# A change to a kernel

A Trainium2 kernel in raw Bass. Each change is traced through the code before it is run; then its result is given, and at the end why.

## The inputs

From the reference program:

~~~python
kernel_name = 'mk_vit_tower_postln_d1_tok_img768_r4_76e0e3'
~~~

The reference program's inputs, by name, type and shape:

~~~text
x: float32 [64, 3, 112, 112]
L0_tok_W: float32 [192, 768]
L0_attn_w_attn: float32 [192, 576]
L0_attn_b_attn: float32 [576]
L0_attn_w_proj: float32 [192, 192]
L0_attn_b_proj: float32 [192]
L0_attn_rel_emb: float32 [511, 16]
L0_ffn_Wg: float32 [8, 192]
L0_ffn_bg: float32 [8]
L0_ffn_Wqkv: float32 [576, 192]
L0_ffn_bqkv: float32 [576]
L0_ffn_Wproj: float32 [192, 192]
L0_ffn_bproj: float32 [192]
L0_ffn_A: float32 [8, 16, 192]
L0_ffn_ba: float32 [8, 16]
L0_ffn_Bm: float32 [8, 576, 16]
L0_ffn_bb: float32 [8, 576]
~~~

## The kernel

This version passes the check below.

~~~python
from contextlib import ExitStack
import concourse.bass as bass
from concourse import mybir
F32 = mybir.dt.float32
BF16 = mybir.dt.bfloat16
U32 = mybir.dt.uint32
ALU = mybir.AluOpType
ACT = mybir.ActivationFunctionType
AX = mybir.AxisListType
S = 49
T = 2 * S
TILES = 32
TOK = TILES * T
NB = 128
BLOCKS = (TOK + NB - 1) // NB
E = 192
C = 96
H = 12
KX = 6
NE = 8
R = 16
ER = NE * R
PB = 64
PP = PB + S
HB = 3
HB2 = 8
TAIL = 64 + S + 1
RING = 6 * T
LEAD = 8
XS = 5
OS = 3
VR = 6
VB = 4
SCALE = 0.25
LORA_SCALE = 2.0
EPS = 1e-5
NEG = -1e30
POS = 4 * NB
V0 = 384
def first_token(b):
    return NB * b
def tokens(b):
    return min(NB, TOK - NB * b)
def last_tile(b):
    return (NB * b + tokens(b) - 1) // T
def first_use(b):
    return max(0, -(-(NB * b - T + 1) // T))
def block_of(t):
    return (T * t + T - 1) // NB
CHAINS = [(1, t) for t in range(LEAD)]
for j in range(TILES - LEAD):
    CHAINS += [(2, j), (1, LEAD + j)]
CHAINS += [(2, j) for j in range(TILES - LEAD, TILES)]
SLOT1 = [CHAINS.index((1, t)) for t in range(TILES)]
SLOT2 = [CHAINS.index((2, t)) for t in range(TILES)]
def by_slot(slots):
    return lambda n: [b for b in range(BLOCKS) if slots[b] == n]
START = [SLOT1[first_use(b)] for b in range(BLOCKS)]
DONE1 = [SLOT1[last_tile(b)] + (b == BLOCKS - 1) for b in range(BLOCKS)]
DONE2 = [SLOT2[last_tile(b)] + (b == BLOCKS - 1) for b in range(BLOCKS)]
FIRST = -3
SLOTS = max(DONE2) + 3
WORK = {n: 0.0 for n in range(-9, SLOTS)}
for n in range(len(CHAINS)):
    WORK[n] += 4
    WORK[n + 1] += 7
for b in range(BLOCKS):
    for n, work in ((DONE1[b] + 2, 4), (DONE1[b] + 3, 5), (DONE1[b] + 4, 2), (DONE2[b] + 2, 4)):
        WORK[n] += work
EMBED = [max(FIRST, n - 3) for n in START]
QKV1 = [max(FIRST + 1, n - 2) for n in START]
QKV2 = [max(DONE1[b] + 5, SLOT2[first_use(b)] - 2) for b in range(BLOCKS)]
PRODUCTS = ((EMBED, 13), (QKV1, 14), (QKV2, 19))
for slots, work in PRODUCTS:
    for n in slots:
        WORK[n] += work
def window(slots, b):
    if slots is EMBED:
        first, last = max(FIRST, START[b] - 8, QKV1[b] - 4), max(FIRST, QKV1[b] - 1)
    elif slots is QKV1:
        first, last = max(FIRST + 1, START[b] - 5, EMBED[b] + 1), max(FIRST + 1, START[b] - 2)
    else:
        first, last = DONE1[b] + 5, max(DONE1[b] + 5, SLOT2[first_use(b)] - 2)
    first, last = max([first] + slots[b - 1:b]), min([last] + slots[b + 1:b + 2])
    apart = [n for n in range(first, last + 1) if n not in slots[:b] + slots[b + 1:]]
    return apart or range(first, last + 1)
for _ in range(40):
    for slots, work in PRODUCTS:
        for b in range(BLOCKS):
            open_slots = window(slots, b)
            WORK[slots[b]] -= work
            slots[b] = min(open_slots, key=lambda n: (WORK[n], abs(n - slots[b])))
            WORK[slots[b]] += work
embeds = by_slot(EMBED)
turns = by_slot(QKV1)
out1 = by_slot([n + 2 for n in DONE1])
turns1 = by_slot([n + 3 for n in DONE1])
routers = by_slot([n + 4 for n in DONE1])
qkv2s = by_slot(QKV2)
out2 = by_slot([n + 2 for n in DONE2])
def moves(t):
    found = []
    for s in range(2):
        at = 0
        while at < S:
            b, row = divmod(T * t + S * s + at, NB)
            k = min(NB - row, S - at)
            found.append((b, row, s, at, k))
            at += k
    return found
def moved(t):
    return 32 * sum(len(moves(u)) for u in range(t % VB, t + 1, VB))
def tiles_from(n, slots):
    return [t for t in range(TILES) if slots[block_of(t)] == n]
def attention(n):
    return CHAINS[n] if 0 <= n < len(CHAINS) else (0, 0)
def pieces(b):
    slot, n = first_token(b) % RING, tokens(b)
    head = min(n, RING - slot)
    return [(slot, 0, head)] + ([(0, head, n - head)] if n > head else [])
def build(nc, x, tok_w, w1a_in, w1b_in, pos_in, const_in, p1_in, lora_in, w2_in, b2_in, p2_in, out):
    with ExitStack() as ctx:
        def sb(name, shape, dt=F32):
            return ctx.enter_context(nc.sbuf_tensor(name, shape, dt))
        def sem(name):
            return ctx.enter_context(nc.semaphore(name))
        ps = ctx.enter_context(nc.psum_tensor("ps", [128, 8, 512], F32))
        const = sb("const", [128, 266])
        ident = const[:, 0:128]
        ident2 = const[:, 128:256]
        kmask = const[0:64, 256:258]
        iota8 = const[:, 258:266]
        ident2_bf = sb("ident2_bf", [128, 128], BF16)
        causal = sb("causal", [128, 6 * S], BF16)
        eps_col = sb("eps_col", [128, 1])
        xs = sb("xs", [128, XS, KX, NB])
        tokw = sb("tokw", [128, KX, E])
        w1a = sb("w1a", [128, 3 * E])
        w1b = sb("w1b", [128, 3 * E])
        p1 = sb("p1", [C + 1, 2, E])
        lora = sb("lora", [C + 1, 2, ER + NE])
        w2 = sb("w2", [C + 1 + NE, 2, 3 * E])
        b2 = sb("b2", [ER, 3 * E])
        p2 = sb("p2", [C + 1, 2, E])
        h = sb("h", [128, BLOCKS, E])
        ht0 = sb("ht0", [128, HB, NB])
        tail = sb("tail", [128, TOK])
        yt = sb("yt", [C + 1, 2, TOK])
        h1t = sb("h1t", [C + 1 + NE, 2, HB2, NB])
        hwt = sb("hwt", [ER, HB2, NB])
        class Layer:
            def __init__(self, n):
                self.q = sb(f"q{n}", [64, 3, RING])
                self.k = sb(f"k{n}", [64, 3, RING])
                self.kbd = [sb(f"kbd{n}_{u}", [64, 2, 3, T]) for u in range(2)]
                self.vrow = [sb(f"vrow{n}_{u}", [128, E]) for u in range(VR)]
                self.vbd = [sb(f"vbd{n}_{u}", [PP, 2, E]) for u in range(VB)]
                self.res = [sb(f"res{n}_{u}", [128, E]) for u in range(2)]
                self.st = sb(f"st{n}", [128, 6])
                self.pad = sb(f"pad{n}", [1, 1])
                self.mv = sb(f"mv{n}", [128, BLOCKS, 2])
                self.lnv = sb(f"lnv{n}", [128, BLOCKS])
                self.rstd = sb(f"rstd{n}", [128, BLOCKS])
                self.shift = sb(f"shift{n}", [128, BLOCKS])
                self.qk_done = sem(f"qk_done{n}")
                self.qk_ready = sem(f"qk_ready{n}")
                self.kbd_ready = sem(f"kbd_ready{n}")
                self.v_done = sem(f"v_done{n}")
                self.v_rows = sem(f"v_rows{n}")
                self.v_ready = [sem(f"v_ready{n}_{u}") for u in range(VB)]
                self.proj_done = sem(f"proj_done{n}")
                self.res_ready = sem(f"res_ready{n}")
                self.st_ready = sem(f"st_ready{n}")
                self.mv_ready = sem(f"mv_ready{n}")
                self.lnv_ready = sem(f"lnv_ready{n}")
                self.rstd_ready = sem(f"rstd_ready{n}")
                self.shift_ready = sem(f"shift_ready{n}")
                self.ln_ready = sem(f"ln_ready{n}")
        L1 = Layer(1)
        L2 = Layer(2)
        probs = [sb(f"probs{u}", [PP, H, 64]) for u in range(2)]
        pt = [sb(f"pt{u}", [PP, 6, PP]) for u in range(2)]
        mx = sb("mx", [PP, H])
        psum = sb("psum", [PP, H])
        rsum = sb("rsum", [PP, H])
        o_sb = [sb(f"o{u}", [128, E]) for u in range(OS)]
        nmax = sb("nmax", [128, BLOCKS])
        ex = sb("ex", [128, NE])
        esum = sb("esum", [128, 1])
        resum = sb("resum", [128, 1])
        top8 = sb("top8", [128, 8])
        idx8 = sb("idx8", [128, 8], U32)
        en = sb("en", [128, NE])
        pick0 = sb("pick0", [128, NE])
        pick1 = sb("pick1", [128, NE])
        comb = sb("comb", [128, 1 + NE])
        hw = sb("hw", [128, ER])
        scores_done = sem("scores_done")
        mx_ready = sem("mx_ready")
        sub_ready = sem("sub_ready")
        exp_ready = sem("exp_ready")
        sum_ready = sem("sum_ready")
        rsum_ready = sem("rsum_ready")
        p_ready = sem("p_ready")
        ptr_done = [sem(f"ptr_done{u}") for u in range(2)]
        pt_ready = [sem(f"pt_ready{u}") for u in range(2)]
        pv_done = sem("pv_done")
        yt_ready = sem("yt_ready")
        emb_done = sem("emb_done")
        h_ready = sem("h_ready")
        htr_done = sem("htr_done")
        ht_ready = sem("ht_ready")
        h1tr_done = sem("h1tr_done")
        h1t_ready = sem("h1t_ready")
        route_done = sem("route_done")
        nmax_ready = sem("nmax_ready")
        ex_ready = sem("ex_ready")
        router_step = sem("router_step")
        hw_ready = sem("hw_ready")
        hwtr_done = sem("hwtr_done")
        hwt_ready = sem("hwt_ready")
        x0_loaded = [sem(f"x0_loaded{u}") for u in range(3)]
        tokw_loaded = [sem(f"tokw_loaded{u}") for u in range(3)]
        x_loaded = [sem(f"x_loaded{u}") for u in range(XS)]
        const_loaded = sem("const_loaded")
        w1a_loaded = sem("w1a_loaded")
        w1b_loaded = sem("w1b_loaded")
        pos_loaded = [sem(f"pos_loaded{u}") for u in range(2)]
        p1_loaded = sem("p1_loaded")
        lora_loaded = sem("lora_loaded")
        w2_loaded = sem("w2_loaded")
        b2_loaded = sem("b2_loaded")
        p2_loaded = sem("p2_loaded")
        out_stored = [sem(f"out_stored{u}") for u in range(OS)]
        pool_step = sem("pool_step")
        masks_ready = sem("masks_ready")
        ones_ready = sem("ones_ready")
        zeros_ready = sem("zeros_ready")
        block = ctx.enter_context(nc.Block())
        @block.sync
        def _(sp):
            def load_x(b):
                sp.dma_start(xs[:, b % XS], x[b]).then_inc(x_loaded[b % XS], 16)
            for u in range(3):
                sp.dma_start(xs[:, 0, 2 * u:2 * u + 2], x[0, :, 2 * u:2 * u + 2]).then_inc(x0_loaded[u], 16)
            load_x(1)
            sp.dma_start(w1a[:], w1a_in).then_inc(w1a_loaded, 16)
            sp.dma_start(w1b[:], w1b_in).then_inc(w1b_loaded, 16)
            sp.dma_start(tail[64:128, 0:POS], pos_in[:, 0:POS]).then_inc(pos_loaded[0], 16)
            load_x(2)
            load_x(3)
            sp.dma_start(p1[:], p1_in).then_inc(p1_loaded, 16)
            sp.dma_start(tail[64:128, POS:TOK], pos_in[:, POS:TOK]).then_inc(pos_loaded[1], 16)
            sp.dma_start(lora[:], lora_in).then_inc(lora_loaded, 16)
            load_x(4)
            sp.dma_start(w2[:], w2_in).then_inc(w2_loaded, 16)
            sp.dma_start(b2[:], b2_in).then_inc(b2_loaded, 16)
            sp.dma_start(p2[:], p2_in).then_inc(p2_loaded, 16)
            def place_values(L, t, slot_of):
                sp.wait_ge(L.v_rows, block_of(t) + 1)
                if t >= VB:
                    sp.wait_ge(pv_done, slot_of[t - VB] + 1)
                for b, row, s, at, k in moves(t):
                    for e in range(2):
                        sp.dma_start(L.vbd[t % VB][e * PB + at:e * PB + at + k, s, e * C:(e + 1) * C],
                                     L.vrow[b % VR][row:row + k, e * C:(e + 1) * C]).then_inc(L.v_ready[t % VB], 16)
            sp.wait_ge(zeros_ready, 2)
            for n in range(FIRST, SLOTS):
                for b in embeds(n):
                    if b + XS < BLOCKS:
                        sp.wait_ge(emb_done, b + 1)
                        load_x(b + XS)
                for t in tiles_from(n - 1, QKV1):
                    place_values(L1, t, SLOT1)
                for t in tiles_from(n - 1, QKV2):
                    place_values(L2, t, SLOT2)
                for b in out2(n):
                    k = tokens(b)
                    sp.wait_ge(L2.ln_ready, b + 1)
                    sp.dma_start(out[first_token(b):first_token(b) + k], o_sb[b % OS][0:k]
                                 ).then_inc(out_stored[b % OS], 16)
            for u in range(OS):
                sp.wait_ge(out_stored[u], 16 * len(range(u, BLOCKS, OS)))
        @block.gpsimd
        def _(pool):
            nc.gpsimd.memset(causal[:], 0.0).then_inc(pool_step, 1)
            pool.wait_ge(pool_step, 1)
            cz = causal[:].rearrange("p (h j) -> p h j", h=6)
            for p0 in (0, PB):
                nc.gpsimd.affine_select(out=cz[p0:p0 + 64], in_=cz[p0:p0 + 64], compare_op=ALU.is_ge, fill=NEG,
                                        base=0, pattern=[[0, 6], [-1, S]], channel_multiplier=1
                                        ).then_inc(pool_step, 1)
            pool.wait_ge(pool_step, 3)
            nc.gpsimd.memset(eps_col[:], EPS)
            pool.wait_ge(const_loaded, 16)
            nc.gpsimd.tensor_copy(ident2_bf[:], ident2).then_inc(masks_ready, 1)
            def block_diagonal(n):
                layer, t = attention(n)
                if not layer:
                    return
                L, slot_of = (L1, SLOT1) if layer == 1 else (L2, SLOT2)
                pool.wait_ge(L.qk_ready, block_of(t) + 1)
                if t >= 2:
                    pool.wait_ge(scores_done, slot_of[t - 2] + 1)
                at = T * t % RING
                for e in range(2):
                    last = nc.gpsimd.tensor_scalar(L.kbd[t % 2][:, e], L.k[:, :, at:at + T], kmask[:, e:e + 1], 1.0,
                                                   ALU.mult, ALU.mult)
                last.then_inc(L.kbd_ready, 1)
            def normalise(L, b, to):
                k = tokens(b)
                pool.wait_ge(L.rstd_ready, b + 1)
                nc.gpsimd.tensor_scalar(L.shift[0:k, b:b + 1], L.mv[0:k, b, 0:1], L.rstd[0:k, b:b + 1], -1.0,
                                        ALU.mult, ALU.mult).then_inc(L.shift_ready, 1)
                pool.wait_ge(L.shift_ready, b + 1)
                nc.gpsimd.tensor_scalar(to, L.res[b % 2][0:k], L.rstd[0:k, b:b + 1], L.shift[0:k, b:b + 1],
                                        ALU.mult, ALU.add).then_inc(L.ln_ready, 1)
            block_diagonal(0)
            block_diagonal(1)
            for n in range(SLOTS):
                for b in out1(n):
                    normalise(L1, b, h[0:tokens(b), b, :])
                for b in out2(n):
                    if b >= OS:
                        pool.wait_ge(out_stored[b % OS], 16 * (b // OS))
                    normalise(L2, b, o_sb[b % OS][0:tokens(b)])
                block_diagonal(n + 2)
        @block.tensor
        def _(pe):
            def embed(b, free):
                k = tokens(b)
                if free:
                    pe.wait_ge(*free)
                if b > 0:
                    pe.wait_ge(x_loaded[b % XS], 16 * ((b - 1) // XS + 1 if b % XS == 0 else b // XS + 1))
                for m in range(KX):
                    if b == 0 and m % 2 == 0:
                        pe.wait_ge(x0_loaded[m // 2], 16)
                        pe.wait_ge(tokw_loaded[m // 2], 16)
                    last = nc.tensor.matmul(ps[0:k, 5, 0:E], xs[:, b % XS, m, 0:k], tokw[:, m, :],
                                            start=(m == 0), stop=(m == KX - 1))
                last.then_inc(emb_done, 1)
                return h_ready, b + 1
            def transpose_h(b, free):
                k = tokens(b)
                if free:
                    pe.wait_ge(*free)
                pe.wait_ge(h_ready, b + 1)
                if b == 0:
                    pe.wait_ge(const_loaded, 16)
                nc.tensor.transpose(ps[:, 6, 0:k], h[0:k, b, 0:128], ident[0:k, 0:k])
                nc.tensor.transpose(ps[0:64, 6, 128:128 + k], h[0:k, b, 128:E], ident[0:k, 0:k]
                                    ).then_inc(htr_done, 1)
                return ht_ready, b + 1
            def project_qk1(b, free):
                k, lo = tokens(b), first_token(b)
                if free:
                    pe.wait_ge(*free)
                for m in range(3):
                    nc.tensor.matmul(ps[:, 4, m * NB:m * NB + k], w1a[:, m * 128:(m + 1) * 128],
                                     ht0[:, b % HB, 0:k], start=True, stop=False)
                    last = nc.tensor.matmul(ps[:, 4, m * NB:m * NB + k], w1b[0:TAIL, m * 128:(m + 1) * 128],
                                            tail[0:TAIL, lo:lo + k], start=False, stop=True)
                last.then_inc(L1.qk_done, 1)
                return L1.qk_ready, b + 1
            def project_qk2(b, free):
                k, lo = tokens(b), first_token(b)
                if free:
                    pe.wait_ge(*free)
                for m in range(3):
                    cols = slice(m * 128, (m + 1) * 128)
                    nc.tensor.matmul(ps[:, 4, m * NB:m * NB + k], w2[0:C, 1, cols], h1t[0:C, 1, b % HB2, 0:k],
                                     start=True, stop=False)
                    nc.tensor.matmul(ps[:, 4, m * NB:m * NB + k], w2[:, 0, cols], h1t[:, 0, b % HB2, 0:k],
                                     start=False, stop=False)
                    last = nc.tensor.matmul(ps[:, 4, m * NB:m * NB + k], b2[:, cols], hwt[:, b % HB2, 0:k],
                                            start=False, stop=True)
                last.then_inc(L2.qk_done, 1)
                return L2.qk_ready, b + 1
            def scores(L, t, n):
                if n > 0:
                    pe.wait_ge(sub_ready, n)
                else:
                    pe.wait_ge(masks_ready, 1)
                if L is L1:
                    for half in range(2):
                        rows = slice(64 * half, 64 * half + 64)
                        nc.tensor.matmul(ps[:, half, 0:6 * S], ident2_bf[rows], causal[rows], start=True, stop=False)
                pe.wait_ge(L.kbd_ready, t + 1)
                at = T * t % RING
                for m in range(3):
                    for half in range(2):
                        for s in range(2):
                            last = nc.tensor.matmul(
                                ps[s * PB:s * PB + S, half, m * T:(m + 1) * T],
                                L.q[32 * half:32 * half + 32, m, at + s * S:at + (s + 1) * S],
                                L.kbd[t % 2][32 * half:32 * half + 32, :, m, s * S:(s + 1) * S],
                                start=(L is L2), stop=(L is L2 or m == 2))
                last.then_inc(scores_done, 1)
            def project_v(L, b, parts, free):
                k = tokens(b)
                if free:
                    pe.wait_ge(*free)
                for m, (src, w) in enumerate(parts):
                    last = nc.tensor.matmul(ps[0:k, 6, 0:E], src[:, 0:k], w[:, V0:V0 + E],
                                            start=(m == 0), stop=(m == len(parts) - 1))
                last.then_inc(L.v_done, 1)
                return L.v_rows, b + 1
            def transpose_probs(n):
                pf = probs[n % 2][:].rearrange("p h j -> p (h j)")
                if n > 0:
                    pe.wait_ge(yt_ready, n)
                pe.wait_ge(p_ready, n + 1)
                for half in range(2):
                    for g in range(3):
                        k = (3 * half + g) * 128
                        last = nc.tensor.transpose(ps[0:PP, 2 + half, g * PP:(g + 1) * PP], pf[:, k:k + PP],
                                                   ident[0:PP, 0:PP])
                    last.then_inc(ptr_done[half], 1)
            def weigh_values(L, t, n):
                pe.wait_ge(L.v_ready[t % VB], moved(t))
                values = L.vbd[t % VB][:].rearrange("p s (c g) -> p s c g", g=6)
                for half in range(2):
                    pe.wait_ge(pt_ready[half], n + 1)
                    for s in range(2):
                        for g in range(3):
                            last = nc.tensor.matmul(
                                ps[32 * g:32 * g + 32, 2, half * T + s * S:half * T + (s + 1) * S],
                                values[:, s, :, 3 * half + g],
                                pt[n % 2][:, 3 * half + g, s * PB:s * PB + S], start=True, stop=True)
                last.then_inc(pv_done, 1)
            def out_project(L, w, b, slot_of, free):
                k, lo = tokens(b), first_token(b)
                if free:
                    pe.wait_ge(*free)
                pe.wait_ge(yt_ready, slot_of[last_tile(b)] + 1)
                nc.tensor.matmul(ps[0:k, 5, 0:E], yt[0:C, 1, lo:lo + k], w[0:C, 1, :], start=True, stop=False)
                nc.tensor.matmul(ps[0:k, 5, 0:E], yt[:, 0, lo:lo + k], w[:, 0, :], start=False, stop=True
                                 ).then_inc(L.proj_done, 1)
                return L.res_ready, b + 1
            def transpose_h1(b, free):
                k = tokens(b)
                if free:
                    pe.wait_ge(*free)
                pe.wait_ge(L1.ln_ready, b + 1)
                for c in range(2):
                    last = nc.tensor.transpose(ps[0:C, 4, c * NB:c * NB + k], h[0:k, b, c * C:(c + 1) * C],
                                               ident[0:k, 0:k])
                last.then_inc(h1tr_done, 1)
                return h1t_ready, b + 1
            def route(b):
                k, lo = tokens(b), first_token(b)
                if b > 0:
                    pe.wait_ge(hwt_ready, b)
                pe.wait_ge(h1t_ready, b + 1)
                nc.tensor.matmul(ps[0:k, 7, 0:ER + NE], h1t[0:C, 1, b % HB2, 0:k], lora[0:C, 1, :],
                                 start=True, stop=False)
                nc.tensor.matmul(ps[0:k, 7, 0:ER + NE], h1t[0:C + 1, 0, b % HB2, 0:k], lora[:, 0, :],
                                 start=False, stop=True).then_inc(route_done, 1)
            def transpose_hw(b):
                k = tokens(b)
                pe.wait_ge(hw_ready, b + 1)
                nc.tensor.transpose(ps[0:1 + NE, 7, 128:128 + k], comb[0:k], ident[0:k, 0:k])
                nc.tensor.transpose(ps[0:ER, 7, 0:k], hw[0:k], ident[0:k, 0:k]).then_inc(hwtr_done, 1)
            def values1(b):
                lo = first_token(b)
                return [(ht0[:, b % HB], w1a[:]), (tail[0:TAIL, lo:lo + tokens(b)], w1b[0:TAIL])]
            def values2(b):
                return [(h1t[0:C, 1, b % HB2], w2[0:C, 1, :]), (h1t[:, 0, b % HB2], w2[:, 0, :]),
                        (hwt[:, b % HB2], b2[:])]
            bank4 = None
            bank5 = None
            bank6 = None
            for n in range(FIRST, SLOTS):
                layer, t = attention(n)
                before, u = attention(n - 1)
                if layer == 1:
                    scores(L1, t, n)
                if layer == 2:
                    scores(L2, t, n)
                for b in out1(n):
                    if b == 0:
                        pe.wait_ge(p1_loaded, 16)
                        pe.wait_ge(ones_ready, 1)
                    bank5 = out_project(L1, p1, b, SLOT1, bank5)
                for b in out2(n):
                    if b == 0:
                        pe.wait_ge(p2_loaded, 16)
                    bank5 = out_project(L2, p2, b, SLOT2, bank5)
                for b in turns(n):
                    bank6 = transpose_h(b, bank6)
                if before:
                    if n == 1:
                        pe.wait_ge(zeros_ready, 2)
                    transpose_probs(n - 1)
                for b in turns1(n):
                    bank4 = transpose_h1(b, bank4)
                for b in qkv2s(n):
                    pe.wait_ge(hwt_ready, b + 1)
                    if b == 0:
                        pe.wait_ge(w2_loaded, 16)
                        pe.wait_ge(b2_loaded, 16)
                    bank6 = project_v(L2, b, values2(b), bank6)
                    bank4 = project_qk2(b, bank4)
                for b in turns(n):
                    pe.wait_ge(ht_ready, b + 1)
                    if b == 0:
                        pe.wait_ge(w1a_loaded, 16)
                        pe.wait_ge(w1b_loaded, 16)
                        pe.wait_ge(pos_loaded[0], 16)
                    if first_token(b) + tokens(b) > POS >= first_token(b):
                        pe.wait_ge(pos_loaded[1], 16)
                    bank6 = project_v(L1, b, values1(b), bank6)
                    bank4 = project_qk1(b, bank4)
                for b in embeds(n):
                    bank5 = embed(b, bank5)
                if before == 1:
                    weigh_values(L1, u, n - 1)
                if before == 2:
                    weigh_values(L2, u, n - 1)
                for b in routers(n):
                    transpose_hw(b)
                for b in turns1(n):
                    if b == 0:
                        pe.wait_ge(lora_loaded, 16)
                    route(b)
        @block.scalar
        def _(act):
            nc.scalar.preload_act_table_set("natural_log_exp_and_others")
            for u in range(3):
                act.dma_start(tokw[:, 2 * u:2 * u + 2], tok_w[:, 2 * u:2 * u + 2]).then_inc(tokw_loaded[u], 16)
            act.dma_start(const[:], const_in).then_inc(const_loaded, 16)
            def take_h(b):
                k = tokens(b)
                act.wait_ge(emb_done, b + 1)
                nc.scalar.copy(h[0:k, b, :], ps[0:k, 5, 0:E]).then_inc(h_ready, 1)
            def take_ht(b):
                k, lo = tokens(b), first_token(b)
                act.wait_ge(htr_done, b + 1)
                if b >= HB:
                    act.wait_ge(L1.qk_done, b - HB + 1)
                nc.scalar.copy(ht0[:, b % HB, 0:k], ps[:, 6, 0:k])
                nc.scalar.copy(tail[0:64, lo:lo + k], ps[0:64, 6, 128:128 + k]).then_inc(ht_ready, 1)
            def take_qk(L, b, slot_of):
                act.wait_ge(L.qk_done, b + 1)
                gone = last_tile(b) - RING // T
                if gone >= 0:
                    act.wait_ge(scores_done, slot_of[gone] + 1)
                src = ps[:, 4, 0:3 * NB].rearrange("p (m n) -> p m n", m=3)
                for slot, at, k in pieces(b):
                    nc.scalar.copy(L.k[:, :, slot:slot + k], src[64:128, :, at:at + k])
                for slot, at, k in pieces(b):
                    last = nc.scalar.activation(L.q[:, :, slot:slot + k], src[0:64, :, at:at + k], ACT.Copy,
                                                scale=SCALE)
                last.then_inc(L.qk_ready, 1)
            def exponent(n):
                act.wait_ge(sub_ready, n + 1)
                p = probs[n % 2][:, :, 0:S]
                nc.scalar.activation(p, p, ACT.Exp).then_inc(exp_ready, 1)
            def take_v(L, b, slot_of):
                k = tokens(b)
                act.wait_ge(L.v_done, b + 1)
                if b >= VR:
                    act.wait_ge(pv_done, slot_of[last_tile(b - VR)] + 1)
                nc.scalar.copy(L.vrow[b % VR][0:k], ps[0:k, 6, 0:E]).then_inc(L.v_rows, 1)
            def take_pt(n):
                if n >= 2:
                    act.wait_ge(pv_done, n - 1)
                for half in range(2):
                    act.wait_ge(ptr_done[half], n + 1)
                    nc.scalar.copy(pt[n % 2][:, 3 * half:3 * half + 3, :].rearrange("p g i -> p (g i)"),
                                   ps[0:PP, 2 + half, 0:3 * PP]).then_inc(pt_ready[half], 1)
            def take_y(n, t):
                act.wait_ge(pv_done, n + 1)
                nc.scalar.copy(yt[0:C, :, T * t:T * t + T],
                               ps[0:C, 2, 0:2 * T].rearrange("p (c t) -> p c t", c=2)).then_inc(yt_ready, 1)
            def take_h1(b):
                k, lo = tokens(b), first_token(b)
                act.wait_ge(h1tr_done, b + 1)
                if b >= HB2:
                    act.wait_ge(L2.qk_done, b - HB2 + 1)
                nc.scalar.copy(h1t[0:C, :, b % HB2, 0:k],
                               ps[0:C, 4, 0:2 * NB].rearrange("p (c t) -> p c t", c=2)[:, :, 0:k]
                               ).then_inc(h1t_ready, 1)
            def router_exp(b):
                k = tokens(b)
                act.wait_ge(nmax_ready, b + 1)
                nc.scalar.activation(ex[0:k], ps[0:k, 7, ER:ER + NE], ACT.Exp, bias=nmax[0:k, b:b + 1],
                                     accum_out=esum[0:k, 0:1]).then_inc(ex_ready, 1)
            def take_hw(b):
                k, lo = tokens(b), first_token(b)
                act.wait_ge(hwtr_done, b + 1)
                nc.scalar.copy(h1t[C:C + 1 + NE, 0, b % HB2, 0:k], ps[0:1 + NE, 7, 128:128 + k])
                nc.scalar.copy(hwt[:, b % HB2, 0:k], ps[0:ER, 7, 0:k]).then_inc(hwt_ready, 1)
            def inverse_deviation(L, b):
                k = tokens(b)
                act.wait_ge(L.mv_ready, b + 1)
                nc.scalar.activation(L.lnv[0:k, b:b + 1], L.mv[0:k, b, 1:2], ACT.Ln, bias=eps_col[0:k, 0:1]
                                     ).then_inc(L.lnv_ready, 1)
                act.wait_ge(L.lnv_ready, b + 1)
                nc.scalar.activation(L.rstd[0:k, b:b + 1], L.lnv[0:k, b:b + 1], ACT.Exp, scale=-0.5
                                     ).then_inc(L.rstd_ready, 1)
            for n in range(FIRST, SLOTS):
                layer, t = attention(n)
                before, u = attention(n - 1)
                for b in routers(n):
                    router_exp(b)
                for b in turns(n):
                    take_ht(b)
                if before:
                    take_pt(n - 1)
                for b in turns1(n):
                    take_h1(b)
                if n == 0:
                    act.wait_ge(masks_ready, 1)
                if layer:
                    exponent(n)
                for b in qkv2s(n):
                    take_v(L2, b, SLOT2)
                    take_qk(L2, b, SLOT2)
                for b in out1(n):
                    inverse_deviation(L1, b)
                for b in out2(n):
                    inverse_deviation(L2, b)
                for b in turns(n):
                    take_v(L1, b, SLOT1)
                    take_qk(L1, b, SLOT1)
                for b in embeds(n):
                    take_h(b)
                if before:
                    take_y(n - 1, u)
                for b in routers(n):
                    take_hw(b)
        @block.vector
        def _(dve):
            nc.vector.memset(probs[0][:], 0.0)
            for u in range(VB):
                last = nc.vector.memset(L1.vbd[u][:], 0.0)
            last.then_inc(zeros_ready, 1)
            nc.vector.memset(probs[1][:], 0.0)
            nc.vector.memset(comb[:], 1.0)
            for u in range(VB):
                last = nc.vector.memset(L2.vbd[u][:], 0.0)
            last.then_inc(zeros_ready, 1)
            nc.vector.memset(yt[C:C + 1, 0, :], 1.0)
            nc.vector.memset(h1t[C:C + 1 + NE, 0], 1.0).then_inc(ones_ready, 1)
            dve.wait_ge(zeros_ready, 2)
            dve.wait_ge(const_loaded, 16)
            score_view = ps[0:PP, 0:2, 0:6 * S].rearrange("p b (h j) -> p b h j", j=S)
            def probs_view(n):
                return probs[n % 2][:].rearrange("p (b h) j -> p b h j", b=2)[:, :, :, 0:S]
            def spread(a):
                return a[:].rearrange("p (b h) -> p b h", b=2)[:, :, :, None].to_broadcast([PP, 2, 6, S])
            def largest(n):
                dve.wait_ge(scores_done, n + 1)
                nc.vector.tensor_reduce(mx[:].rearrange("p (b h) -> p b h", b=2), score_view, AX.X, ALU.max
                                        ).then_inc(mx_ready, 1)
            def subtract(n):
                dve.wait_ge(mx_ready, n + 1)
                if n >= 2:
                    dve.wait_ge(ptr_done[1], n - 1)
                nc.vector.tensor_tensor(probs_view(n), score_view, spread(mx), ALU.subtract
                                        ).then_inc(sub_ready, 1)
            def sum_probs(n):
                dve.wait_ge(exp_ready, n + 1)
                nc.vector.tensor_reduce(psum[:].rearrange("p (b h) -> p b h", b=2), probs_view(n), AX.X, ALU.add
                                        ).then_inc(sum_ready, 1)
            def invert_sums(n):
                dve.wait_ge(sum_ready, n + 1)
                nc.vector.reciprocal(rsum[:], psum[:]).then_inc(rsum_ready, 1)
            def scale_probs(n):
                dve.wait_ge(rsum_ready, n + 1)
                nc.vector.tensor_tensor(probs_view(n), probs_view(n), spread(rsum), ALU.mult).then_inc(p_ready, 1)
            def add_residual(L, b):
                k = tokens(b)
                dve.wait_ge(L.proj_done, b + 1)
                if b >= 2:
                    dve.wait_ge(L.ln_ready, b - 1)
                nc.vector.tensor_tensor(L.res[b % 2][0:k], ps[0:k, 5, 0:E], h[0:k, b, :], ALU.add
                                        ).then_inc(L.res_ready, 1)
            def ln_stats(L, b):
                k = tokens(b)
                dve.wait_ge(L.res_ready, b + 1)
                nc.vector.bn_stats(L.st[0:k], L.res[b % 2][0:k]).then_inc(L.st_ready, 1)
            def ln_aggregate(L, b):
                k = tokens(b)
                dve.wait_ge(L.st_ready, b + 1)
                nc.vector.memset(L.pad[:], 0.0)
                nc.vector.bn_aggr(L.mv[0:k, b, :], L.st[0:k]).then_inc(L.mv_ready, 1)
            def router_max(b):
                k = tokens(b)
                dve.wait_ge(route_done, b + 1)
                nc.vector.tensor_reduce(nmax[0:k, b:b + 1], ps[0:k, 7, ER:ER + NE], AX.X, ALU.max,
                                        negate=True).then_inc(nmax_ready, 1)
            def combine(b):
                k = tokens(b)
                if b > 0:
                    dve.wait_ge(hwtr_done, b)
                dve.wait_ge(ex_ready, b + 1)
                nc.vector.reciprocal(resum[0:k], esum[0:k])
                nc.vector.max(top8[0:k], ex[0:k]).then_inc(router_step, 1)
                dve.wait_ge(router_step, 4 * b + 1)
                nc.vector.tensor_scalar(en[0:k], ex[0:k], resum[0:k, 0:1], LORA_SCALE, ALU.mult, ALU.mult)
                nc.vector.max_index(idx8[0:k], top8[0:k], ex[0:k]).then_inc(router_step, 1)
                dve.wait_ge(router_step, 4 * b + 2)
                nc.vector.scalar_tensor_tensor(out=pick0[0:k], in0=iota8[0:k], scalar=idx8[0:k, 0:1], in1=en[0:k],
                                               op0=ALU.is_equal, op1=ALU.mult)
                nc.vector.scalar_tensor_tensor(out=pick1[0:k], in0=iota8[0:k], scalar=idx8[0:k, 1:2], in1=en[0:k],
                                               op0=ALU.is_equal, op1=ALU.mult).then_inc(router_step, 1)
                dve.wait_ge(router_step, 4 * b + 3)
                nc.vector.tensor_tensor(comb[0:k, 1:1 + NE], pick0[0:k], pick1[0:k], ALU.add).then_inc(router_step, 1)
                dve.wait_ge(router_step, 4 * b + 4)
                nc.vector.tensor_tensor(
                    hw[0:k].rearrange("p (e r) -> p e r", e=NE),
                    ps[0:k, 7, 0:ER].rearrange("p (e r) -> p e r", e=NE),
                    comb[0:k, 1:1 + NE][:, :, None].to_broadcast([k, NE, R]), ALU.mult).then_inc(hw_ready, 1)
            for n in range(SLOTS):
                layer, t = attention(n)
                for b in routers(n):
                    router_max(b)
                if layer:
                    largest(n)
                    subtract(n)
                for b in out1(n):
                    add_residual(L1, b)
                for b in out2(n):
                    add_residual(L2, b)
                for b in out1(n):
                    ln_stats(L1, b)
                for b in out2(n):
                    ln_stats(L2, b)
                for b in routers(n):
                    combine(b)
                for b in out1(n):
                    ln_aggregate(L1, b)
                for b in out2(n):
                    ln_aggregate(L2, b)
                if layer:
                    sum_probs(n)
                    invert_sums(n)
                    scale_probs(n)
_INS = ['x', 'L0_tok_W', 'L0_attn_w_attn', 'L0_attn_b_attn', 'L0_attn_w_proj', 'L0_attn_b_proj', 'L0_attn_rel_emb',
        'L0_ffn_Wg', 'L0_ffn_bg', 'L0_ffn_Wqkv', 'L0_ffn_bqkv', 'L0_ffn_Wproj', 'L0_ffn_bproj', 'L0_ffn_A',
        'L0_ffn_ba', 'L0_ffn_Bm', 'L0_ffn_bb']
_OUT = ((64, 49, 192), 'float32')
def kernel(**inputs):
    import numpy as _np
    import concourse.bacc as _bacc
    from concourse import mybir as _mybir
    from concourse.bass_utils import run_bass_kernel_spmd as _run
    a = {name: _np.asarray(inputs[name]) for name in _INS}
    def zeros(*shape):
        return _np.zeros(shape, _np.float32)
    x = a['x'].reshape(64, 3, 7, 16, 7, 16).transpose(1, 3, 5, 0, 2, 4).reshape(KX, 128, TOK)
    px = zeros(KX, 128, BLOCKS * NB)
    px[:, :, :TOK] = x
    px = px.reshape(KX, 128, BLOCKS, NB).transpose(2, 1, 0, 3)
    tokw = a['L0_tok_W'].T.reshape(KX, 128, E).transpose(1, 0, 2)
    qk = [[(6 * r + 2 * m + e) * 16 + d for r in range(2) for e in range(2) for d in range(16)] for m in range(3)]
    order = [part * E + col for m in range(3) for part in range(2) for col in qk[m]]
    order += [2 * E + (2 * g + e) * 16 + d for e in range(2) for d in range(16) for g in range(6)]
    is_k = [part for m in range(3) for part in range(2) for _ in range(64)]
    order = _np.array(order)
    k_cols = _np.flatnonzero(_np.array(is_k) == 1)
    wa = a['L0_attn_w_attn'][:, order]
    w1a = wa[0:128]
    w1b = zeros(128, 3 * E)
    w1b[0:64] = wa[128:E]
    w1b[65:64 + S, k_cols] = _np.tile(a['L0_attn_rel_emb'][0:S - 1], (1, len(k_cols) // 16))
    w1b[64 + S] = a['L0_attn_b_attn'][order]
    pos = zeros(64, TOK)
    pos[0:S] = _np.tile(_np.eye(S, dtype=_np.float32), (1, TOK // S))
    pos[S] = 1.0
    const = zeros(128, 266)
    const[:, 0:128] = _np.eye(128, dtype=_np.float32)
    const[:, 128:256] = _np.tile(_np.eye(64, dtype=_np.float32), (2, 2))
    for p in range(64):
        const[p, 256 + p // 16 % 2] = 1.0
    const[:, 258:266] = _np.arange(NE, dtype=_np.float32)
    p1 = zeros(C + 1, 2, E)
    p1[0:C] = a['L0_attn_w_proj'].reshape(2, C, E).transpose(1, 0, 2)
    p1[C, 0] = a['L0_attn_b_proj']
    p2 = zeros(C + 1, 2, E)
    p2[0:C] = a['L0_ffn_Wproj'].T.reshape(2, C, E).transpose(1, 0, 2)
    p2[C, 0] = a['L0_ffn_bproj']
    lora = zeros(C + 1, 2, ER + NE)
    lora[0:C, :, 0:ER] = a['L0_ffn_A'].reshape(ER, E).T.reshape(2, C, ER).transpose(1, 0, 2)
    lora[0:C, :, ER:] = a['L0_ffn_Wg'].T.reshape(2, C, NE).transpose(1, 0, 2)
    lora[C, 0, 0:ER] = a['L0_ffn_ba'].reshape(ER)
    lora[C, 0, ER:] = a['L0_ffn_bg']
    w2 = zeros(C + 1 + NE, 2, 3 * E)
    w2[0:C] = a['L0_ffn_Wqkv'].T[:, order].reshape(2, C, 3 * E).transpose(1, 0, 2)
    w2[C, 0] = a['L0_ffn_bqkv'][order]
    w2[C + 1:, 0] = a['L0_ffn_bb'][:, order]
    b2 = a['L0_ffn_Bm'].transpose(0, 2, 1).reshape(ER, 3 * E)[:, order]
    nc = _bacc.Bacc("TRN2", target_bir_lowering=False, num_devices=1)
    arrays, args = {}, []
    for name, laid in (('x', px), ('tokw', tokw), ('w1a', w1a), ('w1b', w1b), ('pos', pos), ('const', const),
                       ('p1', p1), ('lora', lora), ('w2', w2), ('b2', b2), ('p2', p2)):
        laid = _np.ascontiguousarray(laid, dtype=_np.float32)
        arrays[f"in_{name}"] = laid
        args.append(nc.dram_tensor(f"in_{name}", laid.shape, _mybir.dt.from_np(laid.dtype),
                                   kind="ExternalInput").ap())
    args.append(nc.dram_tensor("out_0", (TOK, E), _mybir.dt.from_np(_np.dtype(_OUT[1])), kind="ExternalOutput").ap())
    build(nc, *args)
    r = _run(nc, [arrays], core_ids=[0])
    return r.results[0]["out_0"].reshape(_OUT[0])
~~~

## The check

Each version is built for the chip and then run in the instruction-level simulator with its race detector on. The run must end, and the outputs must be finite and agree with the reference within bounds. A version can fail by a data race, a semaphore race, a deadlock, NaN or inf, wrong values, a read of memory that it has not written, or a refusal by the build. The simulator fills memory that was never written with NaN and refuses most reads of bytes that still belong to an earlier tile.

## Change 1, to the kernel above

~~~diff
--- before.py
+++ after.py
@@ -239,20 +239,13 @@
         block = ctx.enter_context(nc.Block())
         @block.sync
         def _(sp):
-            def load_x(b):
-                sp.dma_start(xs[:, b % XS], x[b]).then_inc(x_loaded[b % XS], 16)
             for u in range(3):
                 sp.dma_start(xs[:, 0, 2 * u:2 * u + 2], x[0, :, 2 * u:2 * u + 2]).then_inc(x0_loaded[u], 16)
-            load_x(1)
             sp.dma_start(w1a[:], w1a_in).then_inc(w1a_loaded, 16)
             sp.dma_start(w1b[:], w1b_in).then_inc(w1b_loaded, 16)
-            sp.dma_start(tail[64:128, 0:POS], pos_in[:, 0:POS]).then_inc(pos_loaded[0], 16)
-            load_x(2)
-            load_x(3)
             sp.dma_start(p1[:], p1_in).then_inc(p1_loaded, 16)
             sp.dma_start(tail[64:128, POS:TOK], pos_in[:, POS:TOK]).then_inc(pos_loaded[1], 16)
             sp.dma_start(lora[:], lora_in).then_inc(lora_loaded, 16)
-            load_x(4)
             sp.dma_start(w2[:], w2_in).then_inc(w2_loaded, 16)
             sp.dma_start(b2[:], b2_in).then_inc(b2_loaded, 16)
             sp.dma_start(p2[:], p2_in).then_inc(p2_loaded, 16)
@@ -266,10 +259,6 @@
                                      L.vrow[b % VR][row:row + k, e * C:(e + 1) * C]).then_inc(L.v_ready[t % VB], 16)
             sp.wait_ge(zeros_ready, 2)
             for n in range(FIRST, SLOTS):
-                for b in embeds(n):
-                    if b + XS < BLOCKS:
-                        sp.wait_ge(emb_done, b + 1)
-                        load_x(b + XS)
                 for t in tiles_from(n - 1, QKV1):
                     place_values(L1, t, SLOT1)
                 for t in tiles_from(n - 1, QKV2):
@@ -337,7 +326,7 @@
                     if b == 0 and m % 2 == 0:
                         pe.wait_ge(x0_loaded[m // 2], 16)
                         pe.wait_ge(tokw_loaded[m // 2], 16)
-                    last = nc.tensor.matmul(ps[0:k, 5, 0:E], xs[:, b % XS, m, 0:k], tokw[:, m, :],
+                    last = nc.tensor.matmul(ps[0:k, 7, 256:256 + E], xs[:, b % XS, m, 0:k], tokw[:, m, :],
                                             start=(m == 0), stop=(m == KX - 1))
                 last.then_inc(emb_done, 1)
                 return h_ready, b + 1
@@ -348,8 +337,8 @@
                 pe.wait_ge(h_ready, b + 1)
                 if b == 0:
                     pe.wait_ge(const_loaded, 16)
-                nc.tensor.transpose(ps[:, 6, 0:k], h[0:k, b, 0:128], ident[0:k, 0:k])
-                nc.tensor.transpose(ps[0:64, 6, 128:128 + k], h[0:k, b, 128:E], ident[0:k, 0:k]
+                nc.tensor.transpose(ps[:, 6, 256:256 + k], h[0:k, b, 0:128], ident[0:k, 0:k])
+                nc.tensor.transpose(ps[0:64, 6, 384:384 + k], h[0:k, b, 128:E], ident[0:k, 0:k]
                                     ).then_inc(htr_done, 1)
                 return ht_ready, b + 1
             def project_qk1(b, free):
@@ -444,7 +433,7 @@
                     pe.wait_ge(*free)
                 pe.wait_ge(L1.ln_ready, b + 1)
                 for c in range(2):
-                    last = nc.tensor.transpose(ps[0:C, 4, c * NB:c * NB + k], h[0:k, b, c * C:(c + 1) * C],
+                    last = nc.tensor.transpose(ps[0:C, 5, 256 + c * NB:256 + c * NB + k], h[0:k, b, c * C:(c + 1) * C],
                                                ident[0:k, 0:k])
                 last.then_inc(h1tr_done, 1)
                 return h1t_ready, b + 1
@@ -468,9 +457,7 @@
             def values2(b):
                 return [(h1t[0:C, 1, b % HB2], w2[0:C, 1, :]), (h1t[:, 0, b % HB2], w2[:, 0, :]),
                         (hwt[:, b % HB2], b2[:])]
-            bank4 = None
-            bank5 = None
-            bank6 = None
+            qk_free = v_free = out_free = emb_free = ht_free = h1t_free = None
             for n in range(FIRST, SLOTS):
                 layer, t = attention(n)
                 before, u = attention(n - 1)
@@ -478,30 +465,30 @@
                     scores(L1, t, n)
                 if layer == 2:
                     scores(L2, t, n)
+                for b in turns(n):
+                    ht_free = transpose_h(b, ht_free)
+                if before:
+                    if n == 1:
+                        pe.wait_ge(zeros_ready, 2)
+                    transpose_probs(n - 1)
                 for b in out1(n):
                     if b == 0:
                         pe.wait_ge(p1_loaded, 16)
                         pe.wait_ge(ones_ready, 1)
-                    bank5 = out_project(L1, p1, b, SLOT1, bank5)
+                    out_free = out_project(L1, p1, b, SLOT1, out_free)
                 for b in out2(n):
                     if b == 0:
                         pe.wait_ge(p2_loaded, 16)
-                    bank5 = out_project(L2, p2, b, SLOT2, bank5)
-                for b in turns(n):
-                    bank6 = transpose_h(b, bank6)
-                if before:
-                    if n == 1:
-                        pe.wait_ge(zeros_ready, 2)
-                    transpose_probs(n - 1)
+                    out_free = out_project(L2, p2, b, SLOT2, out_free)
                 for b in turns1(n):
-                    bank4 = transpose_h1(b, bank4)
+                    h1t_free = transpose_h1(b, h1t_free)
                 for b in qkv2s(n):
                     pe.wait_ge(hwt_ready, b + 1)
                     if b == 0:
                         pe.wait_ge(w2_loaded, 16)
                         pe.wait_ge(b2_loaded, 16)
-                    bank6 = project_v(L2, b, values2(b), bank6)
-                    bank4 = project_qk2(b, bank4)
+                    v_free = project_v(L2, b, values2(b), v_free)
+                    qk_free = project_qk2(b, qk_free)
                 for b in turns(n):
                     pe.wait_ge(ht_ready, b + 1)
                     if b == 0:
@@ -510,10 +497,10 @@
                         pe.wait_ge(pos_loaded[0], 16)
                     if first_token(b) + tokens(b) > POS >= first_token(b):
                         pe.wait_ge(pos_loaded[1], 16)
-                    bank6 = project_v(L1, b, values1(b), bank6)
-                    bank4 = project_qk1(b, bank4)
+                    v_free = project_v(L1, b, values1(b), v_free)
+                    qk_free = project_qk1(b, qk_free)
                 for b in embeds(n):
-                    bank5 = embed(b, bank5)
+                    emb_free = embed(b, emb_free)
                 if before == 1:
                     weigh_values(L1, u, n - 1)
                 if before == 2:
@@ -530,17 +517,24 @@
             for u in range(3):
                 act.dma_start(tokw[:, 2 * u:2 * u + 2], tok_w[:, 2 * u:2 * u + 2]).then_inc(tokw_loaded[u], 16)
             act.dma_start(const[:], const_in).then_inc(const_loaded, 16)
+            act.dma_start(tail[64:128, 0:POS], pos_in[:, 0:POS]).then_inc(pos_loaded[0], 16)
+            def load_x(b):
+                act.dma_start(xs[:, b % XS], x[b]).then_inc(x_loaded[b % XS], 16)
+            for b in range(1, XS):
+                load_x(b)
             def take_h(b):
                 k = tokens(b)
                 act.wait_ge(emb_done, b + 1)
-                nc.scalar.copy(h[0:k, b, :], ps[0:k, 5, 0:E]).then_inc(h_ready, 1)
+                nc.scalar.copy(h[0:k, b, :], ps[0:k, 7, 256:256 + E]).then_inc(h_ready, 1)
+                if b + XS < BLOCKS:
+                    load_x(b + XS)
             def take_ht(b):
                 k, lo = tokens(b), first_token(b)
                 act.wait_ge(htr_done, b + 1)
                 if b >= HB:
                     act.wait_ge(L1.qk_done, b - HB + 1)
-                nc.scalar.copy(ht0[:, b % HB, 0:k], ps[:, 6, 0:k])
-                nc.scalar.copy(tail[0:64, lo:lo + k], ps[0:64, 6, 128:128 + k]).then_inc(ht_ready, 1)
+                nc.scalar.copy(ht0[:, b % HB, 0:k], ps[:, 6, 256:256 + k])
+                nc.scalar.copy(tail[0:64, lo:lo + k], ps[0:64, 6, 384:384 + k]).then_inc(ht_ready, 1)
             def take_qk(L, b, slot_of):
                 act.wait_ge(L.qk_done, b + 1)
                 gone = last_tile(b) - RING // T
@@ -580,7 +574,7 @@
                 if b >= HB2:
                     act.wait_ge(L2.qk_done, b - HB2 + 1)
                 nc.scalar.copy(h1t[0:C, :, b % HB2, 0:k],
-                               ps[0:C, 4, 0:2 * NB].rearrange("p (c t) -> p c t", c=2)[:, :, 0:k]
+                               ps[0:C, 5, 256:256 + 2 * NB].rearrange("p (c t) -> p c t", c=2)[:, :, 0:k]
                                ).then_inc(h1t_ready, 1)
             def router_exp(b):
                 k = tokens(b)
~~~

### Trace

1. The hunks in order.
   - Sync: `load_x` and the loads of x[1..4] and `tail[64:128, 0:POS]` go; the refill `load_x(b + XS)` goes with its wait on `emb_done`.
   - `embed` writes bank 7 columns 256:448 instead of bank 5 columns 0:192.
   - `transpose_h` writes bank 6 columns 256:512 instead of 0:256.
   - `transpose_h1` writes bank 5 columns 256:512 instead of bank 4 columns 0:256.
   - `bank4`, `bank5`, `bank6` become six handles: `qk_free`, `v_free`, `out_free`, `emb_free`, `ht_free`, `h1t_free`.
   - In the tensor loop, `transpose_h` and `transpose_probs` now precede `out_project`.
   - Scalar: the pos load and x[1..4] are issued there; `take_h` refills xs; `take_h`, `take_ht` and `take_h1` read the new columns.

2. Do the moved loads keep their writers and counts? `embed(1)` waits `x_loaded[1]` for 16*(1//5+1)=16, and `for b in range(1, XS): load_x(b)` supplies it. Block 5 waits `x_loaded[0]` for 16*((5-1)//5+1)=16, which `load_x(5)` in `take_h(0)` supplies. Block 10 waits for 16*(9//5+1)=32, the second increment on that slot. The last refill is block 24, from `take_h(19)`. Every slot's increments come from one issuer, and each refill follows the embedding of its slot's former block, so no two are in flight on one semaphore.

3. Can a refill overwrite xs while TensorE still reads it? `load_x(b + XS)` stands behind `act.wait_ge(emb_done, b + 1)` on the same queue, and that increment sits on the last matmul of block b. For slot 0, the three x0 loads were awaited by those matmuls. The pos load writes `tail[64:128, 0:512]`, disjoint from the Sync load at columns 512 and up and from ScalarE's rows 0:64; `pos_loaded[0]` still has one 16 increment.

4. Do the new columns fit and agree between writer and reader? Embed: 256+192=448. H transposes: 256:384 and 384:512. H1 transposes: 256+2*128=512. Each stays within one 512-word bank. Route uses bank 7 columns 0:136 and the hw transposes 0:256, below 256. No bytes overlap. Each matmul group in banks 5 to 7 (six in embed, two in out_project and route, two or three in project_v) is issued without another group between its members, so a `start` that clears bits of the whole bank finds no open group.

5. Does the new tensor order block? In slot n, `transpose_probs(n-1)` waits `p_ready` n, from VectorE's slot n-1, and `yt_ready` n-1, from ScalarE's slot n-1. Neither needs `out_project` of slot n. `out_project` waits `yt_ready` for a tile at least two slots back. The scalar loop takes pt, h1, then the exponentials, and each waits for something TensorE or VectorE can reach. `transpose_h` needs `h_ready` from an earlier slot's embed. No cycle appears.

6. What did the handles guard? Previously each handle covered a whole bank: any writer into bank 5 waited for the reader of its previous contents. Now a bank has two independent handles with readers on other engines. The Trainium skill's PSUM page says that two engines on one bank and 32-partition quadrant collide even at disjoint columns, and that the guard must be by bank and quadrant, not address. So the question is whether other waits order the accesses.

7. Bank 5 by hand. `last_tile(0)=127//98=1` and `last_tile(1)=255//98=2`, with SLOT1 1 and 2. Thus DONE1 is 1 and 2, `out1(3)=[0]`, `out1(4)=[1]`, `turns1(4)=[0]`. In slot 4 TensorE issues `out_project(L1, p1, 1, ...)` into bank 5 columns 0:192, then `transpose_h1(0, None)` into bank 5 columns 256:512 on partitions 0:96.

8. What holds that transpose? `h1t_free` is None at this first use, so only `pe.wait_ge(L1.ln_ready, b + 1)` with value 1 remains. That is GpSimd's normalisation of block 0, which follows `mv_ready` 1 from VectorE's slot 3. Meanwhile VectorE's slot 4 runs `add_residual(L1, 1)`: it waits `proj_done` 2 and reads `ps[0:k, 5, 0:E]`, partitions 0:128. Its completion is `res_ready` 2.

9. Does anything place `res_ready` 2 before the transpose? `ln_ready` 1 depends only on block 0's residual, statistics and rstd. The transpose has no wait on `res_ready`; `out_free` carries that wait only to the next `out_project`. VectorE's read has no wait on `h1tr_done`. Nor does `p_ready` 4, met earlier in the slot, reach into VectorE's slot 4. So TensorE's write and VectorE's read of bank 5, quadrants 0 to 2, are unordered.

10. Does the opposite pairing close? ScalarE's `take_h1(0)` reads bank 5 in slot 4. `out1(5)` is empty, as `last_tile(2)=3` gives slot 3, hence out slot 5; correction: `out1(5)=[2]`. There `out_project(2)` waits `out_free`, `res_ready` 2, and not `h1t_ready`. In slot 5 TensorE first meets `p_ready` 5, which descends from the slot 4 exponentials issued on ScalarE after `take_h1(0)`; strict queue order there orders that read first. This pairing closes, unlike step 9. The same pattern as step 9 recurs in slot 5 with `out_project(2)` and `transpose_h1(1)`.

11. Banks 6 and 7. `transpose_h` of a later block waits `ht_ready` and `h_ready`, not `v_rows`; where its embed was done before the earlier block's `take_v`, only later chain waits could order it. `embed` in bank 7 waits `h_ready`, while `router_max` and `combine` read that bank; where an embed shares a router's slot, nothing in its waits covers them. The slot balancing decides which slots do, so these are only possible.

12. Forecast: loads, columns, counts and waits hold together, and values would be right if timing were kind. The fault met first is the unordered TensorE write and VectorE read of PSUM bank 5 in slot 4, a bank conflict, with later ones likely in banks 6 and 7. The remaining doubt is whether disjoint columns of one bank escape the detector.

Verdict before the run: it fails with a data race (chance of passing: 13 in 100).

### Result

The version failed with a data race.

~~~text
PsumBankConflict: PSUM bank conflict (core 0): DVE READ(ps) and the earlier PE WRITE(ps) both use PSUM bank 5, partitions 0-31, and nothing orders them: the earlier instruction is PE instruction #224 and engine DVE is only synchronized with PE instructions through #222.
Prior Instruction I-1380 :  PE Matmult out=[dt.float32@ps_set+2944:[[4096, 96], [1, 128]]] in=[dt.float32@const_set:[[266, 128], [1, 128]], dt.float32@h_set+96:[[4800, 128], [1, 96]]] start_tensor_calc=True stop_tensor_calc=True is_transpose=True tile_size=(128, 128) tile_position=(0, 0)  update:S[h1tr_done]++1
Current Instruction I-6513 : DVE TensorTensor wait:S[proj_done1]>=2 out=[dt.float32@res1_1_set:[[192, 128], [1, 192]]] in=[dt.float32@ps_set+2560:[[4096, 128], [1, 192]], dt.float32@h_set+192:[[4800, 128], [1, 192]]] op=AluOpType.add  update:S[res_ready1]++1
~~~

## Trying a fix

Steps 7 to 9 found this: PE #224, `h1tr_done`, writes offset 2944 for block 0; DVE reads offset 2560 for block 1, both bank 5. One handle per bank must also close step 11: bank 6, and bank 7 across embed, route and `transpose_hw`.

~~~diff
--- before.py
+++ after.py
@@ -458,5 +458,5 @@
                 return [(h1t[0:C, 1, b % HB2], w2[0:C, 1, :]), (h1t[:, 0, b % HB2], w2[:, 0, :]),
                         (hwt[:, b % HB2], b2[:])]
-            qk_free = v_free = out_free = emb_free = ht_free = h1t_free = None
+            qk_free = bank5 = bank6 = bank7 = None
             for n in range(FIRST, SLOTS):
                 layer, t = attention(n)
@@ -467,5 +467,5 @@
                     scores(L2, t, n)
                 for b in turns(n):
-                    ht_free = transpose_h(b, ht_free)
+                    bank6 = transpose_h(b, bank6)
                 if before:
                     if n == 1:
@@ -476,11 +476,11 @@
                         pe.wait_ge(p1_loaded, 16)
                         pe.wait_ge(ones_ready, 1)
-                    out_free = out_project(L1, p1, b, SLOT1, out_free)
+                    bank5 = out_project(L1, p1, b, SLOT1, bank5)
                 for b in out2(n):
                     if b == 0:
                         pe.wait_ge(p2_loaded, 16)
-                    out_free = out_project(L2, p2, b, SLOT2, out_free)
+                    bank5 = out_project(L2, p2, b, SLOT2, bank5)
                 for b in turns1(n):
-                    h1t_free = transpose_h1(b, h1t_free)
+                    bank5 = transpose_h1(b, bank5)
                 for b in qkv2s(n):
                     pe.wait_ge(hwt_ready, b + 1)
@@ -488,5 +488,5 @@
                         pe.wait_ge(w2_loaded, 16)
                         pe.wait_ge(b2_loaded, 16)
-                    v_free = project_v(L2, b, values2(b), v_free)
+                    bank6 = project_v(L2, b, values2(b), bank6)
                     qk_free = project_qk2(b, qk_free)
                 for b in turns(n):
@@ -498,8 +498,8 @@
                     if first_token(b) + tokens(b) > POS >= first_token(b):
                         pe.wait_ge(pos_loaded[1], 16)
-                    v_free = project_v(L1, b, values1(b), v_free)
+                    bank6 = project_v(L1, b, values1(b), bank6)
                     qk_free = project_qk1(b, qk_free)
                 for b in embeds(n):
-                    emb_free = embed(b, emb_free)
+                    bank7 = embed(b, bank7)
                 if before == 1:
                     weigh_values(L1, u, n - 1)
@@ -507,9 +507,13 @@
                     weigh_values(L2, u, n - 1)
                 for b in routers(n):
+                    pe.wait_ge(*bank7)
                     transpose_hw(b)
+                    bank7 = hwt_ready, b + 1
                 for b in turns1(n):
                     if b == 0:
                         pe.wait_ge(lora_loaded, 16)
+                    pe.wait_ge(*bank7)
                     route(b)
+                    bank7 = hw_ready, b + 1
         @block.scalar
         def _(act):
~~~

Every TensorE writer of banks 5, 6 and 7 now waits for the last reader of that bank; `hw_ready` descends from `router_max`, `router_exp` and `combine`. The new risk is a deadlock. The residual precedes the wait for the exponentials on VectorE, `combine` needs nothing after `embed`, and `take_h` precedes `take_y` and `take_hw`, so no cycle appears. A pass is likely; a hidden fault elsewhere remains possible. Chance of passing: 88 in 100.

The patched version passed the check.

The pass confirms that with one handle per bank this reported pair is ordered and no deadlock appears; the patched version was not run on a chip. It cures the fault. It gives up the overlap of a write to one column range with a read of the other, and keeps the moved loads, columns and tensor order. No run showed a fault in banks 6 or 7 or tested those edits alone.

## Why change 1 failed

The deciding rule is on the Trainium skill's PSUM page: two engines on one bank and quadrant collide, disjoint columns included. In the kernel before the change the H1 transpose wrote bank 4 under `bank4`, and the writers of bank 5 shared `bank5`. A chip would be harmed if the accesses met: status 1004 and mostly wrong data for the read. It was not run there.

The trace in hindsight. Steps 7 to 9 decided it. Step 10's "`out1(5)` is empty" is false, since it is [2]; the step corrects it itself, and its close through `p_ready` 5 holds. The result settles step 12's doubt: columns 384:512 and 0:192 are disjoint and were still reported.

Step 11's bank 6 and bank 7 hazards were left as possible, without slots recounted, and no run shows them. The patched version orders both with `bank6` and `bank7`. The trace left unexamined ScalarE's `take_h1(0)` against `add_residual(L1, 1)`, two readers of bank 5 in slot 4; in the patched version the transpose waits for `res_ready` 2, which orders them too.

To carry over. When a change splits a PSUM bank's single release handle into one per column range, check for each write that some wait covers the last reader of every other range in that bank and quadrant.
